# A change to a kernel

A Trainium2 kernel in Tile for eight cores. Each change is traced through the code before it is run; then its result is given, and at the end why.

## The inputs

From the reference program:

~~~python
kernel_name = 'mk_adaln_d1_jaxref_r4_3e44fa'
_drawn_inputs = setup_float32
def setup_float32(seed: int=0):
    np.random.seed(seed)
    _w = jnp.asarray
    def _L0_attn_setup():
        import jax, jax.numpy as jnp
        import numpy as np
        DIM = 256
        HEADS = 16
        HEAD_DIM = DIM // HEADS
        ROPE_BASE = 500000.0
        SCALE = HEAD_DIM ** (-0.5)
        def _rope_cos_sin(T, dtype=jnp.float32):
            inv_freq = 1.0 / ROPE_BASE ** (jnp.arange(0, HEAD_DIM, 2, dtype=jnp.float32) / HEAD_DIM)
            t = jnp.arange(T, dtype=jnp.float32)
            freqs = t[:, None] * inv_freq[None, :]
            emb = jnp.concatenate([freqs, freqs], axis=-1)
            return (jnp.cos(emb).astype(dtype), jnp.sin(emb).astype(dtype))
        def _rotate_half(x):
            x1, x2 = jnp.split(x, 2, axis=-1)
            return jnp.concatenate([-x2, x1], axis=-1)
        def _apply_rope(x, cos, sin):
            return x * cos + _rotate_half(x) * sin
        key = jax.random.key(0)
        k1, k2, k3 = jax.random.split(key, 3)
        B, T = (4, 1024)
        x = jax.random.normal(k1, (B, T, DIM), dtype=jnp.float32)
        W_qkv = jax.random.normal(k2, (DIM, 3 * DIM), dtype=jnp.float32) * DIM ** (-0.5)
        W_out = jax.random.normal(k3, (DIM, DIM), dtype=jnp.float32) * DIM ** (-0.5)
        return {'x': x, 'W_qkv': W_qkv, 'W_out': W_out}
    _L0_attn_in = _L0_attn_setup()
    def _L0_ffn_setup():
        import jax, jax.numpy as jnp
        import numpy as np
        E = 8
        K = 2
        CF = 1.25
        key = jax.random.key(0)
        kx, kr, kg, ku, kd = jax.random.split(key, 5)
        D, F = (256, 1024)
        x = jax.random.normal(kx, (4, 512, D), dtype=jnp.float32)
        router_w = 0.02 * jax.random.normal(kr, (E, D), dtype=jnp.float32)
        wg = jax.random.normal(kg, (E, D, F), dtype=jnp.float32) / np.sqrt(D)
        wu = jax.random.normal(ku, (E, D, F), dtype=jnp.float32) / np.sqrt(D)
        wd = jax.random.normal(kd, (E, F, D), dtype=jnp.float32) / np.sqrt(F)
        return {'x': x, 'router_w': router_w, 'wg': wg, 'wu': wu, 'wd': wd}
    _L0_ffn_in = _L0_ffn_setup()
    _L0_c = _w((lambda *s: np.random.randn(*s).astype(np.float32) * 0.05)(2, 256))
    _L0_wmod = _w((lambda *s: np.random.randn(*s).astype(np.float32) * 0.05)(256, 6 * 256) * 256 ** (-0.5))
    _d = {'L0_attn_x': _L0_attn_in['x'], 'L0_attn_W_qkv': _L0_attn_in['W_qkv'], 'L0_attn_W_out': _L0_attn_in['W_out'], 'L0_ffn_router_w': _L0_ffn_in['router_w'], 'L0_ffn_wg': _L0_ffn_in['wg'], 'L0_ffn_wu': _L0_ffn_in['wu'], 'L0_ffn_wd': _L0_ffn_in['wd'], 'L0_c': _L0_c, 'L0_wmod': _L0_wmod}
    _x0 = _d['L0_attn_x']
    _d['L0_attn_x'] = jax.random.normal(jax.random.fold_in(jax.random.key(0), 1), (2, 2048, 256), dtype=_x0.dtype)
    del _x0
    return _d
def setup_float32(seed=0):
    import zlib
    import numpy as np
    out = dict(_drawn_inputs(seed))
    spreads = {}
    factors = {'L0_attn_W_qkv': 7.195, 'L0_attn_W_out': 6.558}
    for name, (base, spread) in spreads.items():
        noise = np.random.default_rng([zlib.crc32(name.encode()), seed]).standard_normal(out[name].shape)
        drawn = base * np.exp(spread * noise) if base else spread * noise
        out[name] = jnp.asarray(drawn.astype(out[name].dtype))
    for name, factor in factors.items():
        out[name] = (out[name] * factor).astype(out[name].dtype)
    return out
def setup_inputs():
    return {k: jnp.asarray(v).astype(jnp.bfloat16) for k, v in setup_float32(0).items()}
~~~

## The kernel

This version passes the check below.

~~~python
import numpy as np
import ml_dtypes
import concourse.bass as bass
from concourse import mybir
from concourse.libnrt import CoreAddress, get_dma_mask_from_physical, logical_to_physical_core_id
BF = mybir.dt.bfloat16
F32 = mybir.dt.float32
U32 = mybir.dt.uint32
I32 = mybir.dt.int32
I16 = mybir.dt.int16
AF = mybir.ActivationFunctionType
ALU = mybir.AluOpType
AX = mybir.AxisListType
G8 = [list(range(8))]
CORES = ("core_a", "core_b", "hbm")
CAP = 640
NTH = 16
NPASS = 5
BIG = 1024.0
TILE_ORDER = "slots are in tile order: a later chunk has no row of an exchanged tile, or the repair runs"
INC0 = 3 * 16 + 4 * 8
def input_shard_spec():
    return {
        "L0_attn_x": ("core_a", ("core_b", "hbm"), None),
        "L0_c": ("core_a", None),
        "L0_ffn_wg": (CORES, None, None),
        "L0_ffn_wu": (CORES, None, None),
        "L0_ffn_wd": (CORES, None, None),
    }
def _const_bf():
    p = np.arange(128)
    ident = np.eye(128)
    upper = (p[:, None] < p[None, :]).astype(np.float64)
    ones = np.ones((128, 128))
    blk = (p[:, None] // 16 == p[None, :] // 16).astype(np.float64)
    iota = np.broadcast_to(p[None, :], (128, 128))
    return np.concatenate([ident, upper, ones, blk, iota], 1).astype(ml_dtypes.bfloat16)
def _const_f32():
    p = np.arange(128)
    ident = np.eye(128)
    prow = p[:, None].astype(np.float64)
    thr = np.broadcast_to(np.arange(1, NTH + 1)[None, :], (128, NTH))
    i8 = np.broadcast_to(np.arange(8)[None, :], (128, 8))
    i5 = np.broadcast_to(np.arange(5)[None, :], (128, 5))
    c1 = np.broadcast_to((np.arange(8)[None, :] * 4 + np.arange(4)[:, None] + 1).reshape(1, 32), (128, 32))
    neg = np.full((128, 4), -0.5)
    return np.concatenate([ident, prow, thr, i8, i5, c1, neg], 1).astype(np.float32)
def _const_core():
    inv = (1.0 / 500000.0 ** (np.arange(0, 16, 2, dtype=np.float32) / np.float32(16))).astype(np.float32)
    t = np.arange(2048, dtype=np.float32)
    fr = t[:, None] * inv[None, :]
    emb = np.concatenate([fr, fr], 1).astype(np.float32)
    cos, sin = np.cos(emb), np.sin(emb).copy()
    sin[:, :8] *= -1.0
    bf, f = [], []
    for r in range(8):
        b = (r % 4) * 512
        c, s = cos[b:b + 512], sin[b:b + 512]
        ctok = c.reshape(4, 128, 16).transpose(1, 0, 2).reshape(128, 64)
        stok = s.reshape(4, 128, 16).transpose(1, 0, 2).reshape(128, 64)
        cT = np.tile(c.T, (8, 1)) * 0.25
        sT = np.tile(s.T, (8, 1)) * 0.25
        bf.append(np.concatenate([ctok, stok, cT, sT], 1))
        f.append(np.broadcast_to((np.arange(8) // 4 == r // 4).astype(np.float32)[None], (128, 8)))
    return np.concatenate(bf, 0).astype(ml_dtypes.bfloat16), np.concatenate(f, 0).astype(np.float32)
def kernel(tc, ins, outs):
    nc = tc.nc
    V, S, P, T = nc.vector, nc.scalar, nc.gpsimd, nc.tensor
    out = outs[0]
    cbf_d = nc.inline_tensor(_const_bf(), "cbf")
    cf_d = nc.inline_tensor(_const_f32(), "cf32")
    kb, kf = _const_core()
    ccb_d = nc.inline_tensor(kb, "ccb")
    ccf_d = nc.inline_tensor(kf, "ccf")
    hall = nc.dram_tensor("hall", [4096, 256], BF)
    part = nc.dram_tensor("part", [4096, 256], BF)
    pool_cm = tc.sbuf_pool(name="sb", bufs=1)
    ps_cm = tc.psum_pool(name="ps", bufs=8)
    with pool_cm as sb, ps_cm as ps:
        def st(shape, dt, name, bufs=None):
            return sb.tile(shape, dt, name=name) if bufs is None else sb.tile(shape, dt, name=name, bufs=bufs)
        def bank(dt=F32, n=512):
            return ps.tile([128, n], dt, tag="bk", name="bk")
        x = st([128, 4, 256], BF, "x")
        nc.sync.dma_start(out=x[:], in_=ins["L0_attn_x"][0].rearrange("(t p) d -> p t d", p=128))
        cT = st([128, 2], BF, "cT")
        nc.scalar.dma_start(out=cT[:], in_=ins["L0_c"][0].rearrange("(k p) -> p k", p=128))
        S.preload_act_table_set("natural_log_exp_and_others")
        wmod = st([128, 2, 1536], BF, "wmod")
        wmod_v = ins["L0_wmod"].rearrange("(k p) n -> p k n", p=128)
        nc.sync.dma_start(out=wmod[:, :, 0:512], in_=wmod_v[:, :, 0:512])
        cbf = st([128, 640], BF, "cbf_s")
        nc.sync.dma_start(out=cbf[:], in_=cbf_d[:, :])
        wqkv = st([128, 2, 768], BF, "wqkv")
        wqkv_v = ins["L0_attn_W_qkv"].rearrange("(k p) n -> p k n", p=128)
        nc.sync.dma_start(out=wqkv[:, :, 256:768], in_=wqkv_v[:, :, 256:768])
        nc.sync.dma_start(out=wqkv[:, :, 0:256], in_=wqkv_v[:, :, 0:256])
        pid = nc.sync.partition_id()
        ccb = st([128, 1152], BF, "ccb_s")
        nc.sync.dma_start(out=ccb[:], in_=ccb_d[bass.ds(pid * 128, 128), :])
        ccf = st([128, 8], F32, "ccf_s")
        nc.sync.dma_start(out=ccf[:], in_=ccf_d[bass.ds(pid * 128, 128), :])
        cf = st([128, 194], F32, "cf_s")
        nc.sync.dma_start(out=cf[:], in_=cf_d[:, :])
        nc.sync.dma_start(out=wmod[:, :, 512:1536], in_=wmod_v[:, :, 512:1536])
        wo = st([128, 2, 256], BF, "wo")
        nc.sync.dma_start(out=wo[:], in_=ins["L0_attn_W_out"].rearrange("(k p) n -> p k n", p=128))
        rw = st([8, 256], BF, "rw")
        nc.sync.dma_start(out=rw[:], in_=ins["L0_ffn_router_w"][:, :])
        wg = st([128, 2, 1024], BF, "wg")
        nc.sync.dma_start(out=wg[:], in_=ins["L0_ffn_wg"][0].rearrange("(k p) n -> p k n", p=128))
        wu = st([128, 2, 1024], BF, "wu")
        nc.sync.dma_start(out=wu[:], in_=ins["L0_ffn_wu"][0].rearrange("(k p) n -> p k n", p=128))
        wd = st([128, 8, 256], BF, "wd")
        nc.sync.dma_start(out=wd[:], in_=ins["L0_ffn_wd"][0].rearrange("(k p) n -> p k n", p=128))
        ident, upper, ones, blk, iota = (cbf[:, i * 128:(i + 1) * 128] for i in range(5))
        identf = cf[:, 0:128]
        prow = cf[:, 128:129]
        thr_m = cf[:, 129:145]
        i8 = cf[:, 145:153]
        i5 = cf[:, 153:158]
        c1 = cf[:, 158:190]
        cosk = ccb[:, 0:64].rearrange("p (t d) -> p t d", t=4)
        sink = ccb[:, 64:128].rearrange("p (t d) -> p t d", t=4)
        cosq = ccb[:, 128:640]
        sinq = ccb[:, 640:1152]
        order = tc.manual_schedule(engines={mybir.EngineType.PE, mybir.EngineType.Activation, mybir.EngineType.DVE})
        order.__enter__()
        pidv = nc.vector.snap(nc.vector.partition_id() & 4)
        wz = st([128, 512], BF, "wz")
        V.memset(wz[:], 0.0)
        def warm(n, src=None):
            pw = bank()
            for _ in range(n):
                T.matmul(pw[:], wz[:, 0:128], wz[:] if src is None else src, start=True, stop=True)
        warm(10)
        epsb = st([128, 1], F32, "epsb")
        V.memset(epsb[:], 1e-5)
        tiny = st([128, 1], F32, "tiny")
        V.memset(tiny[:], 1e-37)
        th = st([128, 2], F32, "th")
        stt1 = st([128, 4, 6], F32, "stt1")
        mv1 = st([128, 4, 2], F32, "mv1")
        rs1 = st([128, 4], F32, "rs1")
        xn = st([128, 4, 256], BF, "xn")
        def stats1(t):
            V.bn_stats(stt1[:, t, :], x[:, t, :])
            V.bn_aggr(mv1[:, t, :], stt1[:, t, :])
        def rstd1(h):
            hs = slice(2 * h, 2 * h + 2)
            S.activation(rs1[:, hs], mv1[:, hs, 1], AF.Ln, bias=epsb[:])
            S.activation(rs1[:, hs], rs1[:, hs], AF.Exp, scale=-0.5)
        V.tensor_scalar(th[:], cT[:], -1.0, 80.0, op0=ALU.mult, op1=ALU.min)
        S.activation(th[:], th[:], AF.Exp)
        S.activation(th[:], th[:], AF.Ln, bias=1.0)
        S.activation(th[:], th[:], AF.Exp, scale=-1.0)
        stats1(0)
        stats1(1)
        rstd1(0)
        sil = st([128, 2], F32, "sil")
        hl = st([128, 2, 2], BF, "hl")
        V.tensor_tensor(sil[:], th[:], cT[:], op=ALU.mult)
        V.bn_stats(stt1[:, 2, :], x[:, 2, :])
        V.tensor_copy(hl[:, :, 0], sil[:])
        V.bn_aggr(mv1[:, 2, :], stt1[:, 2, :])
        V.tensor_tensor(hl[:, :, 1], sil[:], hl[:, :, 0], op=ALU.subtract)
        stats1(3)
        rstd1(1)
        srep = st([128, 4, 128], BF, "srep")
        P.tensor_copy(srep[:], hl[:].rearrange("p k h -> p (k h)").unsqueeze(2).to_broadcast([128, 4, 128]))
        def mod_T(mT, cols):
            for i, c in enumerate(cols):
                for k in range(2):
                    for h in range(2):
                        T.matmul(mT[:, i:i + 1], wmod[:, k, c:c + 128], hl[:, k, h:h + 1], start=(k + h == 0), stop=(k + h == 2))
        mT = bank()
        mod_T(mT, (0, 128, 256, 384))
        modc = st([128, 8], F32, "modc")
        for t in range(2):
            V.tensor_scalar(xn[:, t, :], x[:, t, :], mv1[:, t, 0:1], rs1[:, t:t + 1], op0=ALU.subtract, op1=ALU.mult)
        V.tensor_copy(modc[:, 0:2], mT[:, 0:2])
        V.tensor_scalar(modc[:, 2:4], mT[:, 2:4], 1.0, None, op0=ALU.add)
        for t in range(2, 4):
            V.tensor_scalar(xn[:, t, :], x[:, t, :], mv1[:, t, 0:1], rs1[:, t:t + 1], op0=ALU.subtract, op1=ALU.mult)
        hT = st([128, 2, 512], BF, "hT")
        for hf in range(2):
            pt = [bank(BF, 1024), bank(BF, 1024)]
            cs = slice(hf * 256, hf * 256 + 256)
            for k in range(2):
                for u in range(2):
                    T.transpose(pt[k][:, u * 128:(u + 1) * 128], xn[:, 2 * hf + u, k * 128:(k + 1) * 128], ident)
            V.tensor_scalar(hT[:, 0, cs], pt[0][:, 0:256], modc[:, 2:3], modc[:, 0:1], op0=ALU.mult, op1=ALU.add)
            S.activation(hT[:, 1, cs], pt[1][:, 0:256], AF.Identity, scale=modc[:, 3:4], bias=modc[:, 1:2])
        wqs = st([128, 2, 256], BF, "wqs")
        w3 = wqkv[:, :, 0:256].rearrange("p k (h d) -> p k h d", d=16)
        o3 = wqs[:].rearrange("p k (h d) -> p k h d", d=16)
        P.tensor_copy(o3[:, :, :, 0:8], w3[:, :, :, 8:16])
        P.tensor_copy(o3[:, :, :, 8:16], w3[:, :, :, 0:8])
        ksb = st([128, 4, 256], BF, "ksb")
        vsb = st([128, 4, 2, 132], BF, "vsb")
        P.memset(vsb[:, :, :, 128:129], 1.0)
        pks = []
        for t in range(4):
            pk = bank()
            for k in range(2):
                T.matmul(pk[:], hT[:, k, t * 128:(t + 1) * 128], wqkv[:, k, 256:768], start=(k == 0), stop=(k == 1))
            pks.append(pk)
        vv = [pk[:, 256:512].rearrange("p (g c) -> p g c", g=2) for pk in pks]
        S.copy(ksb[:, 0, :], pks[0][:, 0:256])
        V.tensor_copy(vsb[:, 0, :, 0:128], vv[0])
        S.copy(ksb[:, 1, :], pks[1][:, 0:256])
        S.copy(vsb[:, 1, :, 0:128], vv[1])
        for t in (2, 3):
            S.copy(ksb[:, t, :], pks[t][:, 0:256])
        for t in (2, 3):
            S.copy(vsb[:, t, :, 0:128], vv[t])
        qf = st([128, 2, 512], BF, "qf")
        qa = st([128, 2, 512], BF, "qa")
        qb = st([128, 2, 512], BF, "qb")
        qt = st([128, 2, 512], BF, "qt")
        pqs = []
        for g in range(2):
            pr = bank()
            for k in range(2):
                T.matmul(pr[:], wqs[:, k, g * 128:(g + 1) * 128], hT[:, k, :], start=(k == 0), stop=(k == 1))
            pq = bank()
            for k in range(2):
                T.matmul(pq[:], wqkv[:, k, g * 128:(g + 1) * 128], hT[:, k, :], start=(k == 0), stop=(k == 1))
            pqs.append((pq, pr))
        mT2 = bank()
        mod_T(mT2, (768, 896, 1024, 1152))
        pg = bank()
        for i, c in enumerate((512, 1280)):
            n = 0
            for k in range(2):
                for h in range(2):
                    T.matmul(pg[:, i * 256:(i + 1) * 256], srep[:, k * 2 + h, :], wmod[:, k, c:c + 256], start=(n == 0), stop=(n == 3))
                    n += 1
        kt1 = st([128, 4, 256], BF, "kt1")
        kt2 = st([128, 4, 256], BF, "kt2")
        kft = st([128, 4, 256], BF, "kft")
        def krope(u):
            us = slice(2 * u, 2 * u + 2)
            k4 = ksb[:, us, :].rearrange("p t (h d) -> p t h d", d=16)
            a4 = kt1[:, us, :].rearrange("p t (h d) -> p t h d", d=16)
            b4 = kt2[:, us, :].rearrange("p t (h d) -> p t h d", d=16)
            V.tensor_tensor(b4[:, :, :, 0:8], k4[:, :, :, 8:16], sink[:, us, 0:8].unsqueeze(2).to_broadcast([128, 2, 16, 8]), op=ALU.mult)
            V.tensor_tensor(b4[:, :, :, 8:16], k4[:, :, :, 0:8], sink[:, us, 8:16].unsqueeze(2).to_broadcast([128, 2, 16, 8]), op=ALU.mult)
            V.tensor_tensor(a4, k4, cosk[:, us, :].unsqueeze(2).to_broadcast([128, 2, 16, 16]), op=ALU.mult)
            V.tensor_tensor(kt1[:, us, :], kt1[:, us, :], kt2[:, us, :], op=ALU.add)
            V.tensor_scalar(kt2[:, us, :], kt1[:, us, :], 0.0, None, op0=ALU.min)
        def kexp(u):
            us = slice(2 * u, 2 * u + 2)
            S.activation(kt2[:, us, :], kt2[:, us, :], AF.Exp)
        def kmax(u):
            us = slice(2 * u, 2 * u + 2)
            V.tensor_scalar(kt1[:, us, :], kt1[:, us, :], 0.0, None, op0=ALU.max)
        def kfeat(u):
            us = slice(2 * u, 2 * u + 2)
            V.tensor_tensor(kft[:, us, :], kt1[:, us, :], kt2[:, us, :], op=ALU.add)
        krope(0)
        kexp(0)
        krope(1)
        S.copy(qb[:, 0, :], pqs[0][1][:])
        kexp(1)
        kmax(0)
        kmax(1)
        kfeat(0)
        kfeat(1)
        S.copy(qa[:, 0, :], pqs[0][0][:])
        S.copy(qb[:, 1, :], pqs[1][1][:])
        S.copy(qa[:, 1, :], pqs[1][0][:])
        V.tensor_tensor(qa[:, 0, :], qa[:, 0, :], cosq, op=ALU.mult)
        for g in range(2):
            P.tensor_tensor(qb[:, g, :], qb[:, g, :], sinq, op=ALU.mult)
        kvc = st([128, 2, 17], F32, "kvc")
        kvm = st([128, 2, 128], F32, "kvm")
        pvs = [bank(), bank()]
        for t in range(4):
            for g in range(2):
                T.matmul(pvs[g][:, 0:129], kft[:, t, g * 128:(g + 1) * 128], vsb[:, t, g, 0:129], start=(t == 0), stop=(t == 3))
        pm = bank()
        for i, c in enumerate((768, 1024)):
            for k in range(2):
                T.matmul(pm[:, i * 256:(i + 1) * 256], srep[:, k * 2, :], wmod[:, k, c:c + 256], start=(k == 0), stop=(k == 1))
        for g in range(2):
            V.tensor_tensor(kvm[:, g, :], pvs[g][:, 0:128], blk, op=ALU.mult)
            S.copy(kvc[:, g, 16:17], pvs[g][:, 128:129])
        V.tensor_reduce(kvc[:, :, 0:16], kvm[:].rearrange("p g (h v) -> p g v h", v=16), axis=AX.X, op=ALU.add)
        kvr = st([128, 8, 34], F32, "kvr")
        with tc.collective(replica_groups=G8, shared_outs=[kvr[:]], sems=1, stream="kv") as cc:
            inc = cc.remote_dma_broadcast_einops(kvr[:], kvc[:].rearrange("p g f -> p (g f)"), remote_sem=cc.sems[0], repeat="R p f -> S p R f")
            cc.wait_inc(cc.sems[0], inc, acquire=[kvr[:]])
        pgs = st([128, 512], F32, "pgs")
        gab = st([128, 512], F32, "gab")
        S.activation(pgs[:], pg[:], AF.Sign, bias=tiny[:])
        S.activation(gab[:], pg[:], AF.Abs)
        V.tensor_tensor(qa[:, 1, :], qa[:, 1, :], cosq, op=ALU.mult)
        for g in range(2):
            V.tensor_tensor(qa[:, g, :], qa[:, g, :], qb[:, g, :], op=ALU.add)
            V.tensor_scalar(qt[:, g, :], qa[:, g, :], 0.0, None, op0=ALU.min)
            S.activation(qt[:, g, :], qt[:, g, :], AF.Exp)
        V.scalar_tensor_tensor(gab[:, 0:256], gab[:, 0:256], 0.25, pgs[:, 0:256], op0=ALU.max, op1=ALU.mult)
        wog = st([128, 2, 256], BF, "wog")
        P.tensor_tensor(wog[:], wo[:], gab[:, 0:256].unsqueeze(1).to_broadcast([128, 2, 256]), op=ALU.mult)
        kvs = st([128, 2, 17], F32, "kvs")
        V.tensor_reduce(kvs[:].rearrange("p g f -> p (g f)"), kvr[:, bass.ds(pidv, 4), :].rearrange("p r f -> p f r"), axis=AX.X, op=ALU.add)
        warm(4, qt[:, 0, :])
        warm(2, qt[:, 1, :])
        for g in range(2):
            V.tensor_scalar(qa[:, g, :], qa[:, g, :], 0.0, None, op0=ALU.max)
        V.tensor_tensor(qf[:, 0, :], qa[:, 0, :], qt[:, 0, :], op=ALU.add)
        bdk = st([128, 2, 128], BF, "bdk")
        bds = st([128, 2, 8], BF, "bds")
        V.tensor_tensor(bds[:], kvs[:, :, 16:17].to_broadcast([128, 2, 8]), blk[:, 0:128:16].unsqueeze(1).to_broadcast([128, 2, 8]), op=ALU.mult)
        V.tensor_tensor(qf[:, 1, :], qa[:, 1, :], qt[:, 1, :], op=ALU.add)
        for g in range(2):
            V.tensor_tensor(bdk[:, g, :].rearrange("p (h v) -> p h v", v=16), kvs[:, g, 0:16].unsqueeze(1).to_broadcast([128, 8, 16]),
                            blk.rearrange("p (h v) -> p h v", v=16), op=ALU.mult)
        warm(2, qf[:, 0, :])
        S.copy(modc[:, 4:6], mT2[:, 0:2])
        S.activation(modc[:, 6:8], mT2[:, 2:4], AF.Identity, bias=1.0)
        rT = st([128, 2, 8], BF, "rT")
        rTs = st([128, 2, 8], BF, "rTs")
        pr_ = bank(BF, 1024)
        for k in range(2):
            T.transpose(pr_[:, k * 8:(k + 1) * 8], rw[:, k * 128:(k + 1) * 128], ident[0:8, 0:8])
        S.copy(rT[:], pr_[:, 0:16].rearrange("p (k e) -> p k e", k=2))
        for k in range(2):
            S.mul(rTs[:, k, :], pr_[:, k * 8:(k + 1) * 8], modc[:, 6 + k:7 + k])
        sbr = st([128, 2, 128], BF, "sbr")
        P.tensor_copy(sbr[:], modc[:, 4:6].unsqueeze(2).to_broadcast([128, 2, 128]))
        sbbc = st([128, 256], BF, "sbbc")
        cbbc = st([128, 256], BF, "cbbc")
        sbbc0 = st([128, 1], F32, "sbbc0")
        S.copy(sbbc[:], pm[:, 0:256])
        S.activation(cbbc[:], pm[:, 256:512], AF.Identity, bias=1.0)
        S.copy(sbbc0[:], pm[:, 0:1])
        P.tensor_scalar(gab[:, 256:512], gab[:, 256:512], 0.25, None, op0=ALU.max)
        P.tensor_tensor(gab[:, 256:512], gab[:, 256:512], pgs[:, 256:512], op=ALU.mult)
        zt = st([128, 8, 256], BF, "zt")
        P.memset(zt[:, 1:8, :], 0.0)
        P.memset(zt[:, 0, 8:256], 0.0)
        P.tensor_scalar(zt[:, 0, 0:8], kvr[:, :, 0], 0.0, None, op0=ALU.mult)
        part_z = part[:, :].rearrange("(j p a) d -> j p a d", p=128, a=8)
        for j in range(4):
            nc.sync.dma_start(out=part_z[j], in_=zt[:])
        pas = []
        def pa(t):
            return pas[t][:, 0:256]
        pd = bank()
        for t in range(4):
            for g in range(2):
                T.matmul(pd[:, t * 16 + g * 8:t * 16 + g * 8 + 8], qf[:, g, t * 128:(t + 1) * 128], bds[:, g, :], start=True, stop=True)
        pns = [bank(), bank()]
        def pn(t):
            return pns[t // 2][:, (t % 2) * 256:(t % 2) * 256 + 256]
        for t in range(4):
            for g in range(2):
                T.matmul(pn(t)[:, g * 128:(g + 1) * 128], qf[:, g, t * 128:(t + 1) * 128], bdk[:, g, :], start=True, stop=True)
        rden = st([128, 64], F32, "rden")
        V.tensor_scalar(rden[:], pd[:, 0:64], 1e-6, None, op0=ALU.max)
        V.reciprocal(rden[:], rden[:])
        warm(1)
        o_ = st([128, 4, 256], BF, "o_")
        oT = st([128, 4, 2, 128], BF, "oT")
        x1 = st([128, 4, 256], F32, "x1")
        stt2 = st([128, 4, 6], F32, "stt2")
        mv2 = st([128, 4, 2], F32, "mv2")
        rs2 = st([128, 4], F32, "rs2")
        h2n = st([128, 4, 256], BF, "h2n")
        h2b = st([128, 4, 256], BF, "h2b")
        h2T = st([128, 4, 2, 128], BF, "h2T")
        for t in range(4):
            V.tensor_tensor(o_[:, t, :].rearrange("p (h v) -> p h v", v=16), pn(t).rearrange("p (h v) -> p h v", v=16),
                            rden[:, t * 16:(t + 1) * 16].unsqueeze(2).to_broadcast([128, 16, 16]), op=ALU.mult)
        def oTr(t):
            pt = bank(BF, 1024)
            for g in range(2):
                T.transpose(pt[:, g * 128:(g + 1) * 128], o_[:, t, g * 128:(g + 1) * 128], ident)
            S.copy(oT[:, t].rearrange("p g c -> p (g c)"), pt[:, 0:256])
        def wout(t):
            pas.append(bank())
            T.matmul(pa(t), ident, x[:, t, :], start=True, stop=False)
            for g in range(2):
                T.matmul(pa(t), oT[:, t, g, :], wog[:, g, :], start=False, stop=(g == 1))
        oTr(0)
        oTr(1)
        wout(0)
        oTr(2)
        wout(1)
        oTr(3)
        wout(2)
        wout(3)
        pbr = bank()
        for k in range(2):
            T.matmul(pbr[:, 0:8], sbr[:, k, :], rT[:, k, :], start=(k == 0), stop=(k == 1))
        tie = st([128, 8], F32, "tie")
        brs = st([128, 8], F32, "brs")
        P.tensor_scalar(tie[:], i8, -1e-6, None, op0=ALU.mult)
        def stats2(t):
            V.bn_stats(stt2[:, t, :], pa(t))
            V.bn_aggr(mv2[:, t, :], stt2[:, t, :])
        def rstd2(h):
            hs = slice(2 * h, 2 * h + 2)
            S.activation(rs2[:, hs], mv2[:, hs, 1], AF.Ln, bias=epsb[:])
            S.activation(rs2[:, hs], rs2[:, hs], AF.Exp, scale=-0.5)
        def norm2(t):
            V.tensor_scalar(h2n[:, t, :], x1[:, t, :], mv2[:, t, 0:1], rs2[:, t:t + 1], op0=ALU.subtract, op1=ALU.mult)
        pl = bank()
        def router(t):
            pt = bank(BF, 1024)
            for k in range(2):
                T.transpose(pt[:, k * 128:(k + 1) * 128], h2n[:, t, k * 128:(k + 1) * 128], ident)
            return pt
        def logits(t):
            for k in range(2):
                T.matmul(pl[:, t * 8:(t + 1) * 8], h2T[:, t, k, :], rTs[:, k, :], start=(k == 0), stop=(k == 1))
        def hcopy(t, pt):
            S.copy(h2T[:, t].rearrange("p k c -> p (k c)"), pt[:, 0:256])
        stats2(0)
        S.copy(x1[:, 0, :], pa(0))
        stats2(1)
        S.copy(x1[:, 1, :], pa(1))
        rstd2(0)
        stats2(2)
        S.copy(x1[:, 2, :], pa(2))
        norm2(0)
        stats2(3)
        S.copy(x1[:, 3, :], pa(3))
        rstd2(1)
        norm2(1)
        S.copy(brs[:], pbr[:, 0:8])
        P.tensor_tensor(tie[:], tie[:], brs[:], op=ALU.add)
        pt0 = router(0)
        hcopy(0, pt0)
        pt1 = router(1)
        norm2(2)
        hcopy(1, pt1)
        pt2 = router(2)
        norm2(3)
        hcopy(2, pt2)
        logits(0)
        pt3 = router(3)
        logits(1)
        logits(2)
        V.tensor_copy(h2T[:, 3].rearrange("p k c -> p (k c)"), pt3[:, 0:256])
        logits(3)
        lg = st([128, 4, 8], F32, "lg")
        V.tensor_tensor(lg[:], pl[:, 0:32].rearrange("p (t e) -> p t e", t=4), tie[:].unsqueeze(1).to_broadcast([128, 4, 8]), op=ALU.add)
        mx = st([128, 4, 8], F32, "mx")
        for t in range(4):
            V.max(mx[:, t, :], lg[:, t, :])
        ex = st([128, 4, 8], F32, "ex")
        V.tensor_tensor(ex[:], lg[:], mx[:, :, 0:1].to_broadcast([128, 4, 8]), op=ALU.subtract)
        S.activation(ex[:], ex[:], AF.Exp)
        msk = st([128, 4, 8], F32, "msk")
        V.tensor_tensor(msk[:], lg[:], mx[:, :, 1:2].to_broadcast([128, 4, 8]), op=ALU.is_ge)
        V.tensor_tensor(msk[:], msk[:], ex[:], op=ALU.mult)
        den = st([128, 4], F32, "den")
        V.tensor_reduce(den[:], ex[:], axis=AX.X, op=ALU.add)
        p12 = st([128, 4], F32, "p12")
        V.tensor_reduce(p12[:], msk[:], axis=AX.X, op=ALU.add)
        V.scalar_tensor_tensor(den[:], den[:], 1e-6, p12[:], op0=ALU.mult, op1=ALU.add)
        V.reciprocal(den[:], den[:])
        wsel = st([128, 8, 4], F32, "wsel")
        V.tensor_tensor(wsel[:].rearrange("p e t -> p t e"), msk[:], den[:].unsqueeze(2).to_broadcast([128, 4, 8]), op=ALU.mult)
        w_r = st([128, 8, 4], F32, "w_r")
        with tc.collective(replica_groups=G8, shared_outs=[w_r[:]], sems=1, stream="w") as cc:
            inc = cc.remote_dma_broadcast_einops(w_r[:], wsel[:], remote_sem=cc.sems[0], rearrange="R p S f -> S p R f")
            cc.wait_inc(cc.sems[0], inc, acquire=[w_r[:]])
        order.__exit__(None, None, None)
        iotax = st([128, 128, 32], BF, "iotax")
        z0 = st([128, 1], F32, "z0")
        P.tensor_scalar(z0[:], w_r[:, 0, 0:1], 0.0, None, op0=ALU.mult)
        for cq in range(4):
            S.activation(iotax[:, :, cq * 8:cq * 8 + 8], iota.unsqueeze(2).to_broadcast([128, 128, 8]), AF.Identity, bias=z0[:])
        ev = st([128, 4, 8, 256], BF, "ev")
        i5x = st([128, 5, 32], BF, "i5x")
        P.tensor_copy(i5x[:], i5.unsqueeze(2).to_broadcast([128, 5, 32]))
        scn = st([128, 65], F32, "scn")
        zer = st([128, 64], F32, "zer")
        P.memset(zer[:], 0.0)
        P.memset(scn[:, 0:1], 0.0)
        P.tensor_tensor(h2b[:], h2n[:], cbbc[:].unsqueeze(1).to_broadcast([128, 4, 256]), op=ALU.mult)
        P.tensor_tensor(h2b[:, :, 1:256], h2b[:, :, 1:256], sbbc[:, 1:256].unsqueeze(1).to_broadcast([128, 4, 255]), op=ALU.add)
        sb0 = st([128, 1], F32, "sb0")
        P.tensor_scalar(sb0[:], w_r[:, 0, 0:1], 0.0, sbbc0[:], op0=ALU.mult, op1=ALU.add)
        P.tensor_scalar(h2b[:, :, 0], h2b[:, :, 0], sb0[:], None, op0=ALU.add)
        with tc.collective(replica_groups=G8, shared_outs=[hall[:, :]], sems=1, stream="h") as cc:
            inc = cc.remote_dma_broadcast_einops(hall[:, :], h2b[:], remote_sem=cc.sems[0], repeat="R p t d -> S (R t p) d")
            cc.wait_inc(cc.sems[0], inc, acquire=[hall[:, :]])
        wf = w_r[:].rearrange("p r t -> p (r t)")
        base = st([128, 4, 32], BF, "base")
        P.tensor_scalar(base[:, 0, :], prow.to_broadcast([128, 32]), -128.0, None, op0=ALU.add)
        P.tensor_copy(base[:, 1, :], c1)
        wt = w_r[:].rearrange("p r t -> p t r")
        b4 = base[:].rearrange("p a (t r) -> p a t r", t=4)
        V.tensor_copy(b4[:, 2], wt)
        V.tensor_tensor(b4[:, 3], wt, b4[:, 2], op=ALU.subtract)
        thr = st([128, NTH], F32, "thr", 2)
        lo = st([128, 1], F32, "lo", 2)
        V.memset(lo[:], 1e-30)
        step = 1.0 / NTH
        V.tensor_scalar(thr[:], thr_m, step, None, op0=ALU.mult)
        wb = wf.unsqueeze(2).to_broadcast([128, 32, NTH])
        for i in range(NPASS):
            cmp_ = st([128, 32, NTH], BF, "cmp", 2)
            pc = bank()
            for eng, j0, j1 in ((V, 0, 20), (V, 20, 32)):
                eng.tensor_tensor(cmp_[:, j0:j1, :], wb[:, j0:j1, :], thr[:].unsqueeze(1).to_broadcast([128, j1 - j0, NTH]), op=ALU.is_ge)
            for j in range(8):
                T.matmul(pc[:, 0:4 * NTH], ones, cmp_[:, 4 * j:4 * j + 4, :].rearrange("p a b -> p (a b)"), start=(j == 0), stop=(j == 7))
            last = i == NPASS - 1
            prep = st([128, NTH], F32, "prep", 2)
            if last:
                V.tensor_scalar(prep[:, 0:1], lo[:], step, None, op0=ALU.add)
            else:
                V.tensor_scalar(prep[:], thr_m, step / NTH, lo[:], op0=ALU.mult, op1=ALU.add)
            cnt = st([128, NTH], F32, "cnt", 2)
            V.tensor_reduce(cnt[:], pc[:, 0:4 * NTH].rearrange("p (a b) -> p b a", b=NTH), axis=AX.X, op=ALU.add)
            kj = st([128, NTH], F32, "kj", 2)
            kk = st([128, 1], F32, "kk", 2)
            V.tensor_scalar(kj[:], cnt[:], float(CAP) + 0.5, 0.0, op0=ALU.is_gt, op1=ALU.add, accum_out=kk[:])
            lo_n = st([128, 1], F32, "lo", 2)
            if last:
                hi_ = st([128, 1], F32, "hi_")
                V.scalar_tensor_tensor(hi_[:], kk[:], step, prep[:, 0:1], op0=ALU.mult, op1=ALU.add)
                V.scalar_tensor_tensor(lo_n[:], kk[:], step, lo[:], op0=ALU.mult, op1=ALU.add)
            else:
                thr = st([128, NTH], F32, "thr", 2)
                V.scalar_tensor_tensor(thr[:], kk[:].to_broadcast([128, NTH]), step, prep[:], op0=ALU.mult, op1=ALU.add)
                V.scalar_tensor_tensor(lo_n[:], kk[:], step, lo[:], op0=ALU.mult, op1=ALU.add)
                step /= NTH
            lo = lo_n
        gb16 = st([128, 2, 32], BF, "gb16")
        g4 = gb16[:].rearrange("p a (t r) -> p a t r", t=4)
        V.tensor_scalar(g4[:, 0], wt, hi_[:], None, op0=ALU.is_ge)
        V.scalar_tensor_tensor(g4[:, 1], wt, lo[:], g4[:, 0], op0=ALU.is_ge, op1=ALU.subtract)
        gflat = gb16[:].rearrange("p a c -> p (a c)")
        pp2 = bank()
        T.matmul(pp2[:, 0:64], ones, gflat, start=True, stop=True)
        pp = bank()
        T.matmul(pp[:, 0:64], upper, gflat, start=True, stop=True)
        V.tensor_tensor_scan(scn[:, 1:65], pp2[:, 0:64], zer[:], 0.0, op0=ALU.add, op1=ALU.add)
        ab = st([128, 2, 32], F32, "ab")
        V.scalar_tensor_tensor(ab[:].rearrange("p a c -> p (a c)"), scn[:, 0:64], -BIG, pp[:, 0:64], op0=ALU.add, op1=ALU.add)
        V.tensor_tensor(ab[:], ab[:], gb16[:], op=ALU.mult)
        order2 = tc.manual_schedule(engines={mybir.EngineType.PE, mybir.EngineType.DVE})
        order2.__enter__()
        posi = st([128, 3, 32], I16, "posi")
        V.scalar_tensor_tensor(posi[:, 0, :], ab[:, 0, :], BIG, ab[:, 1, :], op0=ALU.add, op1=ALU.add)
        V.tensor_scalar(posi[:, 2, :], posi[:, 0, :], 7, None, op0=ALU.logical_shift_right)
        V.tensor_scalar(posi[:, 1, :], posi[:, 0, :], 127, None, op0=ALU.bitwise_and)
        A = st([128, 128, 32], BF, "A")
        oh5 = st([128, 5, 32], BF, "oh5")
        pay = st([128, 4, 5, 32], BF, "pay")
        pi = bank()
        def build(eng, q):
            cs = slice(q * 8, q * 8 + 8)
            eng.tensor_tensor(A[:, :, cs], iotax[:, :, cs], posi[:, 1, cs].unsqueeze(1).to_broadcast([128, 128, 8]), op=ALU.is_equal)
        V.tensor_tensor(oh5[:], i5x[:], posi[:, 2, :].unsqueeze(1).to_broadcast([128, 5, 32]), op=ALU.is_equal)
        V.tensor_tensor(pay[:], oh5[:].unsqueeze(1).to_broadcast([128, 4, 5, 32]), base[:].unsqueeze(2).to_broadcast([128, 4, 5, 32]), op=ALU.mult)
        build(V, 0)
        build(V, 1)
        build(V, 2)
        build(V, 3)
        for c in range(32):
            T.matmul(pi[:, 0:20], A[:, :, c], pay[:, :, :, c].rearrange("p a b -> p (a b)"), start=(c == 0), stop=(c == 31))
        inv = st([128, 4, 5], F32, "inv")
        V.tensor_copy(inv[:, 0, :], pi[:, 0:5])
        idg = st([128, 5], I32, "idg")
        V.scalar_tensor_tensor(idg[:], pi[:, 5:10], 128.0, inv[:, 0, :], op0=ALU.mult, op1=ALU.add)
        V.tensor_copy(inv[:, 1:4, :], pi[:, 5:20].rearrange("p (a b) -> p a b", b=5))
        gidx = idg[:].bitcast(U32)
        wsl = st([128, 5], F32, "wsl")
        V.tensor_tensor(wsl[:], inv[:, 2, :], inv[:, 3, :], op=ALU.add)
        emp = st([128, 5], F32, "emp")
        V.tensor_scalar(emp[:], inv[:, 1, :], 0.5, 8192.0, op0=ALU.is_lt, op1=ALU.mult)
        ids = st([128, 5], I32, "ids")
        idf = st([128, 5], F32, "idf")
        V.scalar_tensor_tensor(idf[:], inv[:, 1, :], 128.0, inv[:, 0, :], op0=ALU.mult, op1=ALU.add)
        V.tensor_tensor(ids[:], idf[:], emp[:], op=ALU.add)
        sidx = ids[:].bitcast(U32)
        order2.__exit__(None, None, None)
        hg = [st([128, 256], BF, f"hg{c}") for c in range(5)]
        for c in range(5):
            P.indirect_dma_start(out=hg[c][:], out_offset=None, in_=hall[:, :],
                                 in_offset=bass.IndirectOffsetOnAxis(ap=gidx[:, c:c + 1], axis=0),
                                 bounds_check=4095, oob_is_err=False)
        hgT = st([128, 2, 640], BF, "hgT")
        act = st([128, 8, 640], BF, "act")
        yo = [st([128, 256], BF, f"yo{c}") for c in range(5)]
        acc = st([128, 4, 8, 256], BF, "acc")
        sg = [st([128, 256], F32, f"sg{i}") for i in range(4)]
        nsg = [0]
        scat = []
        early = []
        def load_T(c):
            pt = bank(BF, 1024)
            for k in range(2):
                T.transpose(pt[:, k * 128:(k + 1) * 128], hg[c][:, k * 128:(k + 1) * 128], ident)
            V.tensor_copy(hgT[:, :, c * 128:(c + 1) * 128], pt[:, 0:256].rearrange("p (k s) -> p k s", k=2))
        def gate_up(f, c0, c1_):
            a, b = c0 * 128, c1_ * 128
            p12_ = bank() if b - a <= 256 else None
            n = b - a
            for h, w in enumerate((wg, wu)):
                for k in range(2):
                    T.matmul(p12_[:, h * 256:h * 256 + n], w[:, k, f * 128:(f + 1) * 128], hgT[:, k, a:b], start=(k == 0), stop=(k == 1))
            s_ = sg[nsg[0] % 4]
            nsg[0] += 1
            S.activation(s_[:, 0:n], p12_[:, 0:n], AF.Silu)
            V.tensor_tensor(act[:, f, a:b], s_[:, 0:n], p12_[:, 256:256 + n], op=ALU.mult)
        def down(c):
            py = bank()
            for f in range(8):
                T.matmul(py[:, 0:256], act[:, f, c * 128:(c + 1) * 128], wd[:, f, :], start=(f == 0), stop=(f == 7))
            V.tensor_scalar(yo[c][:], py[:, 0:256], wsl[:, c:c + 1], None, op0=ALU.mult)
            si = P.indirect_dma_start(out=part[:, :], out_offset=bass.IndirectOffsetOnAxis(ap=sidx[:, c:c + 1], axis=0),
                                      in_=yo[c][:], in_offset=None, bounds_check=4095, oob_is_err=False)
            for o in scat:
                tc.declare_no_dep(si.ins, o.ins, reason="each expert slot holds a different token row")
            for o in early:
                tc.declare_no_dep(si.ins, o.ins, reason=TILE_ORDER)
            scat.append(si)
        ev_free = [acc[:], ev[:]]
        part_v = part[:, :].rearrange("(s t p) d -> s t p d", t=4, p=128)
        out_v = out.rearrange("b s d -> (b s) d").rearrange("(r t p) d -> t p r d", t=4, p=128)
        y = st([128, 4, 256], BF, "y")
        one = st([128, 1], F32, "one")
        between = st([128, 1], F32, "between")
        rgate = st([128, 256], F32, "rgate")
        x1g = st([128, 4, 256], F32, "x1g")
        with tc.collective(replica_groups=G8, shared_outs=ev_free, sems=10, stream="c") as cc:
            def exchange(t):
                inc = cc.remote_dma_broadcast_einops(acc[:, t], part_v[:, t], remote_sem=cc.sems[t], rearrange="R S p d -> S p R d", local_sem=cc.sems[9])
                cc.wait_inc(cc.sems[t], inc, acquire=[acc[:, t]])
                for o in scat[t + 2:]:
                    tc.declare_no_dep(cc.last_trigger.ins, o.ins, reason=TILE_ORDER)
                early.append(cc.last_trigger)
            pcs = {}
            def residual(t):
                pcs[t] = bank()
                T.matmul(pcs[t][:, 0:256], identf, x1g[:, t, :], start=True, stop=False)
            def combine(t):
                for r in range(8):
                    T.matmul(pcs[t][:, 0:256], ident, acc[:, t, r, :], start=False, stop=(r == 7))
                V.tensor_tensor(y[:, t, :], pcs[t][:, 0:256], gab[:, 256:512], op=ALU.mult)
            def peer(arm):
                rank = arm.logical % 8
                me = logical_to_physical_core_id(arm.logical, arm.node_id_4)
                root = logical_to_physical_core_id(arm.logical - rank, arm.node_id_4)
                return rank, CoreAddress.from_physical(root), get_dma_mask_from_physical(me, root)
            def send(t, rank, dst, mask):
                cc.remote_dma(ev[:, t, rank, :], y[:, t, :], remote_sem=cc.sems[4 + t], pid=dst.pnc, routing_id=dst.rid,
                              dma_engine_mask=mask, local_sem=cc.sems[8])
            def store(tiles, last):
                for arm in tc.SwitchCoreId([mybir.EngineType.Pool, mybir.EngineType.SP], n=128):
                    rank, dst, mask = peer(arm)
                    if rank == 0:
                        cc.wait_entry_barrier(synchronizes=[])
                        for t in tiles:
                            cc.wait_inc(cc.sems[4 + t], INC0, acquire=[ev[:, t, 1:8, :]])
                            nc.sync.dma_start(out=out_v[t, :, 0, :], in_=y[:, t, :])
                            nc.sync.dma_start(out=out_v[t, :, 1:8, :], in_=ev[:, t, 1:8, :])
                    else:
                        for t in tiles:
                            send(t, rank, dst, mask)
                        if last:
                            cc.wait_inc(cc.sems[8], 4 * bin(mask).count("1"), acquire_for_writing=[y[:]], block_collective=True)
            order3 = tc.manual_schedule(engines={mybir.EngineType.PE, mybir.EngineType.DVE, mybir.EngineType.Activation, mybir.EngineType.Pool})
            order3.__enter__()
            warm(8)
            load_T(0)
            warm(1)
            for f in range(8):
                gate_up(f, 0, 1)
                if f == 3:
                    load_T(1)
                if f == 5:
                    load_T(2)
                    V.tensor_scalar(one[:], hgT[:, 0, 0:1], 0.0, 1.0, op0=ALU.mult, op1=ALU.add)
                if f == 7:
                    V.tensor_scalar(rgate[:], gab[:, 256:512], one[:], None, op0=ALU.mult)
                    V.reciprocal(rgate[:], rgate[:])
                    P.tensor_tensor(x1g[:], x1[:], rgate[:].unsqueeze(1).to_broadcast([128, 4, 256]), op=ALU.mult)
            for f in range(8):
                gate_up(f, 1, 3)
                if f == 2:
                    load_T(3)
                if f == 4:
                    load_T(4)
            down(0)
            for f in range(8):
                gate_up(f, 3, 5)
                if f == 0:
                    down(1)
                    exchange(0)
                if f == 2:
                    down(2)
            exchange(1)
            down(3)
            down(4)
            residual(0)
            combine(0)
            P.memset(between[:], 0.0)
            exchange(2)
            store((0,), False)
            exchange(3)
            residual(1)
            warm(3)
            combine(1)
            residual(2)
            residual(3)
            warm(4)
            combine(2)
            combine(3)
            order3.__exit__(None, None, None)
            store((1, 2, 3), True)
            cc.wait_inc(cc.sems[9], 4 * nc.gpsimd.remote_dma_broadcast_local_sem_inc, acquire_for_writing=[part[:, :]], block_collective=True)
~~~

## The check

Each version is built for the chip and then run in the instruction-level simulator with its race detector on. The run must end, and the outputs must be finite and agree with the reference within bounds. A version can fail by a data race, a semaphore race, a deadlock, NaN or inf, wrong values, a read of memory that it has not written, or a refusal by the build. The simulator fills memory that was never written with NaN and refuses most reads of bytes that still belong to an earlier tile. Tile gives a tile its slot at its first write; tiles of one tag take their slots in the order in which the code first writes them, while other ready work may be reordered; a deadlock over slots is found when the kernel is built.

## Change 1, to the kernel above

~~~diff
--- before.py
+++ after.py
@@ -43,8 +43,8 @@
     i8 = np.broadcast_to(np.arange(8)[None, :], (128, 8))
     i5 = np.broadcast_to(np.arange(5)[None, :], (128, 5))
     c1 = np.broadcast_to((np.arange(8)[None, :] * 4 + np.arange(4)[:, None] + 1).reshape(1, 32), (128, 32))
-    neg = np.full((128, 4), -0.5)
-    return np.concatenate([ident, prow, thr, i8, i5, c1, neg], 1).astype(np.float32)
+    lim = np.broadcast_to(np.repeat([256, 384, 512, 4096], 8)[None, :], (128, 32))
+    return np.concatenate([ident, prow, thr, i8, i5, c1, lim], 1).astype(np.float32)
 def _const_core():
     inv = (1.0 / 500000.0 ** (np.arange(0, 16, 2, dtype=np.float32) / np.float32(16))).astype(np.float32)
     t = np.arange(2048, dtype=np.float32)
@@ -100,7 +100,7 @@
         nc.sync.dma_start(out=ccb[:], in_=ccb_d[bass.ds(pid * 128, 128), :])
         ccf = st([128, 8], F32, "ccf_s")
         nc.sync.dma_start(out=ccf[:], in_=ccf_d[bass.ds(pid * 128, 128), :])
-        cf = st([128, 194], F32, "cf_s")
+        cf = st([128, 222], F32, "cf_s")
         nc.sync.dma_start(out=cf[:], in_=cf_d[:, :])
         nc.sync.dma_start(out=wmod[:, :, 512:1536], in_=wmod_v[:, :, 512:1536])
         wo = st([128, 2, 256], BF, "wo")
@@ -120,6 +120,7 @@
         i8 = cf[:, 145:153]
         i5 = cf[:, 153:158]
         c1 = cf[:, 158:190]
+        lim = cf[:, 190:222]
         cosk = ccb[:, 0:64].rearrange("p (t d) -> p t d", t=4)
         sink = ccb[:, 64:128].rearrange("p (t d) -> p t d", t=4)
         cosq = ccb[:, 128:640]
@@ -582,6 +583,15 @@
         V.scalar_tensor_tensor(idf[:], inv[:, 1, :], 128.0, inv[:, 0, :], op0=ALU.mult, op1=ALU.add)
         V.tensor_tensor(ids[:], idf[:], emp[:], op=ALU.add)
         sidx = ids[:].bitcast(U32)
+        late = st([128, 2, 32], F32, "late")
+        late_n = st([128, 1], F32, "late_n")
+        late_r = st([128, 8], F32, "late_r")
+        late_t = st([128, 1], F32, "late_t")
+        late_s = st([128, 1], BF, "late_s")
+        flag = st([128, 1], I32, "flag")
+        V.tensor_tensor(late[:, 0, :], posi[:, 0, :], lim, op=ALU.is_ge)
+        V.scalar_tensor_tensor(late[:, 1, :], posi[:, 0, :], float(CAP), late[:, 0, :], op0=ALU.is_lt, op1=ALU.mult)
+        V.tensor_reduce(late_n[:], late[:, 1, :], axis=AX.X, op=ALU.add)
         order2.__exit__(None, None, None)
         hg = [st([128, 256], BF, f"hg{c}") for c in range(5)]
         for c in range(5):
@@ -632,7 +642,7 @@
         between = st([128, 1], F32, "between")
         rgate = st([128, 256], F32, "rgate")
         x1g = st([128, 4, 256], F32, "x1g")
-        with tc.collective(replica_groups=G8, shared_outs=ev_free, sems=10, stream="c") as cc:
+        with tc.collective(replica_groups=G8, shared_outs=ev_free + [late_r[:]], sems=11, stream="c") as cc:
             def exchange(t):
                 inc = cc.remote_dma_broadcast_einops(acc[:, t], part_v[:, t], remote_sem=cc.sems[t], rearrange="R S p d -> S p R d", local_sem=cc.sems[9])
                 cc.wait_inc(cc.sems[t], inc, acquire=[acc[:, t]])
@@ -671,6 +681,8 @@
                             cc.wait_inc(cc.sems[8], 4 * bin(mask).count("1"), acquire_for_writing=[y[:]], block_collective=True)
             order3 = tc.manual_schedule(engines={mybir.EngineType.PE, mybir.EngineType.DVE, mybir.EngineType.Activation, mybir.EngineType.Pool})
             order3.__enter__()
+            inc = cc.remote_dma_broadcast_einops(late_r[:].unsqueeze(2), late_n[:], remote_sem=cc.sems[10], repeat="R p f -> S p R f", local_sem=cc.sems[9])
+            cc.wait_inc(cc.sems[10], inc, acquire=[late_r[:]])
             warm(8)
             load_T(0)
             warm(1)
@@ -693,6 +705,13 @@
                     load_T(4)
             down(0)
             for f in range(8):
+                if f == 4:
+                    V.tensor_reduce(late_t[:], late_r[:], axis=AX.X, op=ALU.add)
+                    V.tensor_copy(late_s[:], late_t[:])
+                if f == 6:
+                    pl_ = bank()
+                    T.matmul(pl_[:, 0:1], ones, late_s[:], start=True, stop=True)
+                    V.tensor_copy(flag[:], pl_[:, 0:1])
                 gate_up(f, 3, 5)
                 if f == 0:
                     down(1)
@@ -718,4 +737,16 @@
             combine(3)
             order3.__exit__(None, None, None)
             store((1, 2, 3), True)
-            cc.wait_inc(cc.sems[9], 4 * nc.gpsimd.remote_dma_broadcast_local_sem_inc, acquire_for_writing=[part[:, :]], block_collective=True)
+            cc.wait_inc(cc.sems[9], 5 * nc.gpsimd.remote_dma_broadcast_local_sem_inc, acquire_for_writing=[part[:, :], late_n[:]], block_collective=True)
+        redo = nc.values_load(flag[0:1, 0:1], engines=[mybir.EngineType.Pool, mybir.EngineType.SP, mybir.EngineType.PE, mybir.EngineType.DVE], min_val=0, max_val=1 << 20)
+        with tc.If(redo > 0):
+            with tc.collective(replica_groups=G8, shared_outs=[acc[:], ev[:]], sems=6, stream="r") as cr:
+                for t in range(3):
+                    inc = cr.remote_dma_broadcast_einops(acc[:, t], part_v[:, t], remote_sem=cr.sems[t], rearrange="R S p d -> S p R d")
+                    cr.wait_inc(cr.sems[t], inc, acquire=[acc[:, t]])
+                for t in range(3):
+                    residual(t)
+                    combine(t)
+                    inc = cr.remote_dma_broadcast_einops(ev[:, t], y[:, t, :], remote_sem=cr.sems[3 + t], repeat="R p d -> S p R d")
+                    cr.wait_inc(cr.sems[3 + t], inc, acquire=[ev[:, t]])
+                    nc.sync.dma_start(out=out_v[t], in_=ev[:, t])
~~~

### Trace

1. The diff, hunk by hunk.
   - `_const_f32`: `neg` (4 columns) gives way to `lim` (32 columns).
   - `cf` widens from 194 to 222 columns, and `lim = cf[:, 190:222]` names the new part.
   - Six small SBUF tiles are added. Three DVE instructions at the end of `order2` write `late` and `late_n`.
   - Collective "c": `late_r` joins `shared_outs`, and `sems` goes from 10 to 11.
   - Start of `order3`: a broadcast of `late_n` on `cc.sems[10]`, with local count on `cc.sems[9]`.
   - Third `gate_up` loop: at f=4 DVE reduces `late_r`; at f=6 one matmul goes into a new "bk" bank, copied to `flag`.
   - Tail: the wait on `cc.sems[9]` goes from 4 to 5 increments. Then come a register load and an `If` holding collective "r".

2. Constant width. The columns are 128 + 1 + 16 + 8 + 5 + 32 = 190, and `lim` adds 32, giving 222. The DRAM constant, the tile and `cf[:, 190:222]` agree. The one DMA `cf[:] <- cf_d[:, :]` fills all of it before any read. No printed line reads `neg`. `np.repeat([256, 384, 512, 4096], 8)` orders columns as t*8 + r, the same order as `g4` with "(t r)".

3. Do the limits match the orders given up? `exchange(0)` is traced after `down(0)` and `down(1)`, so chunks 2 and up, slots 256 and above, are not waited for. `exchange(1)` follows `down(2)`: limit 384. `exchange(2)` follows all five downs, but `scat[4:]` drops chunk 4: limit 512. `exchange(3)` takes `scat[5:]`, which is empty: no limit, and 4096 serves. All four values agree.

4. The late arithmetic. A token in group 0 has `ab = slot - 1024`, so `posi[:, 0, :]` is its slot. An unselected token has 1024. `late[:, 0, :]` is 1 where the slot reaches the limit; `late[:, 1, :]` also requires slot < 640, which removes 1024. All of `posi[:, 0, :]` was written earlier in `order2`. DVE reads int16 and fp32 together here, and the Trainium skill says that integers are converted to fp32 inside and are exact below 2^24. Both inputs start at partition 0 and every output is SBUF fp32, so no rule on two SBUF inputs in different quadrants is touched. The reduction accumulates into fp32, so a low-precision check has nothing to find.

5. What value does `flag` take? There are 4096 tokens with two choices over eight experts, about 1024 per expert against CAP = 640. The selected tokens come to roughly 160 per tile. Tile 0 then ends near slot 160, tile 1 near 320 and tile 2 near 480, against limits of 256, 384 and 512. The tie group could carry a tile-0 token to a late slot: it takes slots after all of group 0. After five passes the interval is 16^-5, about 1e-6, so it usually holds only the 641st weight, at slot 640, which `is_lt` against 640 excludes. The passing version also has no repair and agrees with the reference, so its late rows cannot be many. A zero flag is likely, though not proved by the code.

6. The broadcast operands. `late_n` is [128, 1]; `late_r[:].unsqueeze(2)` is [128, 8, 1]; the pattern "R p f -> S p R f" has f = 1. This has the form of `kvr` [128, 8, 34] with `kvc` [128, 34]. Rank R fills column R of every peer, so after eight arrivals all eight columns are written. The runs are 4 bytes, which is slow by the DMA rule on short transfers but not declared illegal. `late_r` is in `shared_outs`, so peers may write only after its owner has signalled; nothing local writes it beforehand.

7. Can the early broadcast on Pool lock the cores? Each core's send needs only its own `late_n`, made by DVE in `order2`, and the entry signals for `acc`, `ev` and `late_r`, none of which has an earlier use. Even if `cc.wait_inc(cc.sems[10], inc, ...)` held Pool, each peer's send precedes its own wait. The `hg` gathers are traced before `order3` and need no `late_r`. There is no cycle. At f=4 DVE waits for `late_r`, which depends on the peers' `order2` only and not on their later downs.

8. Semaphores. `cc.sems[0..3]` serve the exchanges, 4..7 the sends, 8 the local count of the sends, 9 the local count of broadcasts, and 10 is new and used once. On sem 9 there are now five broadcasts: late plus t = 0..3. The only wait on it is `5 * nc.gpsimd.remote_dma_broadcast_local_sem_inc`, the full sum. The warning about two DMAs in flight on one semaphore concerns intermediate values; no partial value is waited for. `late_n` is in `acquire_for_writing`, so its source is covered too.

9. The bank at f=6. Eight "bk" banks rotate. The sequence near it is the `gate_up` bank for f=5, then `pl_`, then the `gate_up` bank for f=6. `pl_` is released by `V.tensor_copy(flag[:], pl_[:, 0:1])`, which follows directly on DVE. The matmul needs `late_s`, written by DVE at f=4, two trips earlier. No `pcs` bank is alive yet, since `residual(0)` comes after `down(4)`. The operands are `ones` [128, 128] bf16 and `late_s` [128, 1] bf16, the output is one fp32 column with `start=True`, and no other group is open in that bank. The rounding of `late_s` to bf16 cannot turn a positive count into zero. `flag` is written on all 128 partitions as int32, and partition 0 is read.

10. Do the cores agree on the branch? Every core sums the same [128, 8] data with the same instructions, so `redo` is equal everywhere. A collective inside the `If` is entered by all or by none; a split entry that would hang is ruled out.

11. The body of the `If`. It uses PE (`residual`, `combine`), DVE (write of `y`), Pool (broadcasts) and SP (`nc.sync.dma_start`); those four are exactly the `engines` list. `x1g`, `identf`, `ident` and `gab` are all written earlier. Three `pcs` banks are needed and eight exist. The exchange reads of `part_v` come after the collective whose last wait acquires `part`. `ev` and `acc` are offered again only after their earlier readers. Shapes: `out_v[t]` is [128, 8, 256], as is `ev[:, t]`. If taken, every core would store into its `out`, where earlier only rank 0 did; whether `out` is per core is not in the printed lines. Whether the builder admits a collective under `tc.If`, and what it does about Activation, is also not printed.

12. Space. New bytes per partition are 112 in `cf`, 256 in `late` and under 250 for the rest with padding. The large tiles add up to roughly 170 KiB of about 208, so there is room.

13. Weighing. Arithmetic, bank order, semaphore totals and core agreement all close. The riskiest new access is the remote write of `late_r`, closed by its place in `shared_outs` and by `cc.wait_inc(cc.sems[10], inc, acquire=[late_r[:]])`. What stays open is builder acceptance of the conditional collective, and the small chance of a taken branch. The forecast is that the version passes, with a refusal or a hang around the `If` as the main alternatives.

Verdict before the run: it passes the check (chance of passing: 71 in 100).

### Result

The version passed the check.

## Why change 1 passed

A near version failed with a data race:

~~~text
concourse.bass_interp.WorkerRaceCondition: Worker process crashed during simulation: 2 (exit code 1), 3 (exit code 1), 4 (exit code 1), 5 (exit code 1), 7 (exit code 1), 8 (exit code 1)
Worker 2 raised bass_rust.RaceCondition: Single-core race (core 1)
[cut]
~~~

From that version to this one:

~~~diff
--- before.py
+++ after.py
@@ -587,4 +587,5 @@
         late_n = st([128, 1], F32, "late_n")
         late_r = st([128, 8], F32, "late_r")
+        late_t = st([128, 1], F32, "late_t")
         late_s = st([128, 1], BF, "late_s")
         flag = st([128, 1], I32, "flag")
@@ -706,6 +707,6 @@
             for f in range(8):
                 if f == 4:
-                    V.tensor_reduce(late_n[:], late_r[:], axis=AX.X, op=ALU.add)
-                    V.tensor_copy(late_s[:], late_n[:])
+                    V.tensor_reduce(late_t[:], late_r[:], axis=AX.X, op=ALU.add)
+                    V.tensor_copy(late_s[:], late_t[:])
                 if f == 6:
                     pl_ = bank()
~~~

The easiest place to break is the source of the new broadcast. `cc.remote_dma_broadcast_einops(late_r[:].unsqueeze(2), late_n[:], ...)` reads `late_n` while the DMA is in flight. `cc.wait_inc(cc.sems[10], inc, acquire=[late_r[:]])` orders later accesses to `late_r`; it says that the rows have arrived here, not that this core's own sends have finished reading `late_n`. The count that the kernel acquires to free the source is the one on `cc.sems[9]`, by `acquire_for_writing=[part[:, :], late_n[:]]` at the end of the collective.

In the printed version nothing writes `late_n` between the broadcast and that point: the sum at f=4 goes to `late_t` and `late_s` is copied from it. The near version wrote `V.tensor_reduce(late_n[:], late_r[:], ...)` there, with the send to a slower peer possibly still reading. Its message says "Single-core race (core 1)" and is cut before the pair, but the diff moves only this DVE write and the copy's read to `late_t`. Two reads of `late_n` do not race, so the pair is this write against the broadcast's read of `late_n`. The rule comes from the tools: by default a `wait_inc` does not by itself protect a buffer that it does not name.

The repair arm is likely untaken; the result shown does not say whether it executed.

On a chip. No chip run of this version is shown, and a pass in the simulator leaves that open.

The trace in hindsight. The forecast was right, but the trace came only near the deciding point: step 8 says "`late_n` is in `acquire_for_writing`, so its source is covered too", without asking whether anything writes `late_n` earlier. Step 13 names the write of `late_r` as riskiest; the risk lay in the source.

Step 7's "Even if `cc.wait_inc(cc.sems[10], inc, ...)` held Pool" left open what is settled: by default the call executes nothing and holds no engine. Step 11 rests the arm's reads of `part_v` on the last wait that "acquires `part`", but `acquire_for_writing` holds back only later writes; those reads must be ordered behind the scatters by Tile's own tracking of `part`. Step 5's likely zero flag and step 12's "roughly 170 KiB" are estimates.

The result settles that the builder accepts the collective under `tc.If`. It does not settle the values computed when the arm is taken.

To carry over. When a `repeat=` or `rearrange=` broadcast with `local_sem=` is added, look for every later write to its source before the local-send count is acquired: waiting for the received buffer does not release this core's own source.
